# A change to a kernel

A Trainium2 kernel in raw Bass. Each change is traced through the code before it is run; then its result is given, and at the end why.

## The inputs

The reference program's inputs, by name, type and shape:

~~~text
x: float32 [4, 256, 256]
ctx_2048: float32 [4, 1601, 256]
mask_BxSx4224_bf0: bool [4, 256, 528]
L0_attn_w_qkv: float32 [768, 256]
L0_attn_w_out: float32 [256, 256]
L0_xattn_wq: float32 [256, 256]
L0_xattn_wk: float32 [256, 256]
L0_xattn_wv: float32 [256, 256]
L0_xattn_wo: float32 [256, 256]
L0_ffn_w_gate: float32 [1024, 256]
L0_ffn_w_up: float32 [1024, 256]
L0_ffn_w_down: float32 [256, 1024]
L1_attn_Wq: float32 [256, 2048]
L1_attn_Wkvc: float32 [256, 64]
L1_attn_Wkdec: float32 [64, 512]
L1_attn_Wvdec: float32 [64, 512]
L1_attn_Wqrope: float32 [256, 1024]
L1_attn_Wkrope: float32 [64, 256]
L1_attn_Wo: float32 [3072, 256]
L1_xattn_Wq: float32 [256, 256]
L1_xattn_Wg: float32 [256, 256]
L1_xattn_bg: float32 [256]
L1_xattn_Wkv: float32 [512, 256]
L1_xattn_Wo: float32 [256, 256]
L1_ffn_w_gate: float32 [256, 8]
L1_ffn_w1: float32 [8, 256, 512]
L1_ffn_w3: float32 [8, 256, 512]
L1_ffn_w2: float32 [8, 512, 256]
~~~

## The kernel

This version passes the check below. Parts that the changes do not touch are left out, as marked.

~~~python
import numpy as np
import concourse.bass as bass
from concourse import mybir
from contextlib import ExitStack
F32 = mybir.dt.float32
F32R = mybir.dt.float32r
BF16 = mybir.dt.bfloat16
U32 = mybir.dt.uint32
I32 = mybir.dt.int32
ACT = mybir.ActivationFunctionType
ALU = mybir.AluOpType
AX = mybir.AxisListType.X
P = 128
B, S, E = 4, 256, 256
KT = E // P
TPB = S // P
NT = B * TPB
# ... lines 18 to 39 left out
PAIRS = H1 // 2
# ... lines 41 to 77 left out
def build(nc, d, xs, ys, out):
    with ExitStack() as ctx:
# ... lines 80 to 92 left out
            def cut(self, *shape, dt=F32):
                n = int(np.prod(shape))
                words = -(-n // 2) if dt == BF16 else n
                assert self.at + words <= self.words, (self.at, words, self.words)
                v = arena[:, self.base + self.at:self.base + self.at + words]
                self.at += words
                if dt != F32:
                    v = v.bitcast(dt)
                names = " ".join("abcd"[:len(shape)])
                if len(shape) == 1:
                    return v
                return v.rearrange(f"p ({names}) -> p {names}", **dict(zip("abcd", shape)))
        PS = [ctx.enter_context(nc.psum_tensor(f"bank{i}", [P, 512], F32)) for i in range(8)]
# ... lines 106 to 142 left out
        arena = sb("arena", [P, N2 + N1 + N3])
        U2, U1, U3 = Region(0, N2), Region(N2, N1), Region(N2 + N1, N3)
# ... lines 145 to 157 left out
        w_vo = U1.cut(PAIRS, E)
# ... lines 159 to 162 left out
        U1.start(KT * H1 * P + PAIRS * E)
        w_qh = U1.cut(KT, H1, P)
        U1.start(w_qr_at)
        dx = [U1.cut(2, KT, S), U1.cut(2, KT, S)]
        w_f32 = U2.cut(3, 2 * FF)
        U2.start(0)
        w_oh = U2.cut(H1, E)
        qT = U3.cut(2, KT, S)
        kmask = U3.cut(2, KT, 8, S)
        sm = U3.cut(4, 4, P)
        PT = U3.cut(4, 4, P)
        U3.start(0)
        pair = lambda *shape: [U3.cut(*shape), U3.cut(*shape)]
        xq = pair(KT, S)
        xk = pair(KT, S)
        xv = pair(TPB, E)
        prob = U3.cut(KEYS + 1)[:, 0:KEYS]
        probT = pair(CB + TPB, P)
        ek_at = U3.at
        kf_lo = U3.cut(3, 2 * E)
        kf_at = U3.at
        kf_hi = U3.cut(2, 2 * E)
        xo = U3.cut(E)
        xoT = U3.cut(KT, P)
        fr = U3.cut(E)
        fq = U3.cut(NT, E, dt=BF16)
        U3.start(ek_at)
        m1 = U3.cut(KT, E + 2)
        U3.start(kf_at)
        m1T = U3.cut(KT, E)
        U3.start(2560)
        fqT = U3.cut(2, KT, S, dt=BF16)
        sg = U3.cut(2, 512)
        hh = U3.cut(2, FF)
        hr = U3.cut(FF)
        hq = U3.cut(2, FF, dt=BF16)
        hqT = U3.cut(2, FF // P, P, dt=BF16)
        U3.start(0)
        cT = U3.cut(S)
        cR = U3.cut(2, TPB, LAT)
        kg = U3.cut(2, KV1, S)
        qe = U3.cut(3, 2, S)
        dp = U3.cut(6, 3, P)
        dpT = U3.cut(4, 3 * P)
        doT = U3.cut(PAIRS, S)
        w_all = arena[:, 0:NE * EXP_W].rearrange("p (e w) -> p e w", e=NE)
        late = Region(NE * EXP_W, N2 + N1 + N3 - NE * EXP_W)
        eq = late.cut(2, 512)
        qf = late.cut(2, KT, S)
        eat = late.cut(2, KT, S)
        eav = late.cut(2, TPB, E)
        late.start(9984 - (NE * EXP_W - N2 - N1))
        gate = late.cut(B, KT, S)
        router_at = late.at
        late.start(0)
        xg = late.cut(2, E)
        xgT = late.cut(2, KT, P)
        sa = late.cut(FI)
        hs = late.cut(FI)
        hT = late.cut(FM, P)
        yt = late.cut(2, E)
        late.start(router_at)
        rt = late.cut(NT, NE)
        rt2 = late.cut(NT, NE)
        wgt = late.cut(NT, NE)
        slots = late.cut(NT, NE)
        rtop = late.cut(NT)
        rsm = late.cut(NT)
        rsi = late.cut(NT)
        shi = late.cut(NT)
        ssm = late.cut(NT)
        w_lo, w_hi = late.cut(NT), late.cut(NT)
        rcmp = late.cut(TPB, NE, NE)
        rcm2 = late.cut(TPB, NE, NE)
        kept16 = late.cut(NT, NE, dt=BF16)
        before16 = late.cut(P, dt=BF16)
        ones16 = late.cut(P, dt=BF16)
        tok_rows = late.cut(2, NT, dt=U32)
        out_rows = late.cut(2, NT, dt=U32)
        chosen = late.cut(NT, NE)
        etiles = late.cut(NE)
        eends = late.cut(NE)
        eskip = late.cut(NE)
        tcmp = late.cut(TILES, NE)
        tab = late.cut(2, TILES)
        table = late.cut(2, TILES, dt=I32)
# ... lines 249 to 261 left out
        names = """ld_const ld_x ld_xrow ld_attn0 ld_x0 ld_x1 ld_ctxT ld_ctxR ld_ffn ld_lat ld_cbias ld_wq ld_wo ld_out
            const_set ln_var ln_rstd ln_done xT_raw xT_done
# ... lines 264 to 270 left out
            d_t d_t_sb d_o d_o_sb d_y
# ... lines 272 to 276 left out
        G = {n: sem(n) for n in names}
# ... lines 278 to 294 left out
        def _(sp):
            def load(dst, src, s):
                sp.dma_start(dst, src).then_inc(G[s], 16)
# ... lines 298 to 304 left out
                load(w_x0[:, n, :, :], d[f"w_x0_{n}"], "ld_x0")
            def load_ctxT(b):
                load(ctxT[LO], d["ctxT"][b], "ld_ctxT")
            def load_ctxR(b):
                src = d["ctx"][b]
                load(ctxR[LO][:, 0:CB - 1, 0:E], src[0:(CB - 1) * P, :].rearrange("(t p) e -> p t e", p=P), "ld_ctxR")
                load(ctxR[LO][0:CLAST, CB - 1, 0:E], src[(CB - 1) * P:CTX, :], "ld_ctxR")
            load_ctxT(0)
            load_ctxR(0)
            for n in range(5):
                load(w_x1[:, n, :, :], d[f"w_x1_{n}"], "ld_x1")
            load(bg[:, :], d["bg"], "ld_x1")
            for n in range(3):
                load(w_f32[:, n, :], d[f"w_f{n}"], "ld_ffn")
            sp.wait_ge(G["const_set"], 6)
            xs_tiles = xs.rearrange("(t p) e -> p t e", p=P)
            for at in range(0, ROWS // P, NT):
                n = min(NT, ROWS // P - at)
                load(xs_tiles[:, at:at + n, :], zeros.unsqueeze(1).broadcast_to([P, n, E]), "ld_zero")
            load(w_kvc[:, :, :], d["w_kvc"], "ld_lat")
            load(w_ki[:, :, 0:LAT], d["eye4"], "ld_lat")
            load(w_kr[:, :, :], d["w_kr"], "ld_lat")
            load(w_kd[:, :, :], d["w_kd"], "ld_lat")
            load(w_vd[:, :, :], d["w_vd"], "ld_lat")
            load(w_rt[:, :, :], d["w_rt"], "ld_lat")
            for b in range(1, B):
                sp.wait_ge(G["b_s"], 4 * TPB * b)
                sp.wait_ge(G["x_k"], CP * b)
                load_ctxT(b)
                sp.wait_ge(G["b_o"], TPB * b)
                sp.wait_ge(G["x_m1"], CP * b)
                load_ctxR(b)
            sp.wait_ge(G["w_tern"], 3)
            load(w_oh, d["w_oh"], "ld_wo")
            sp.wait_ge(G["b_o"], 2 * B)
            load(w_qT, d["w_qT"], "ld_wq")
            load(w_qr, d["w_qr"], "ld_wq")
            for n in range(NE):
# ... lines 343 to 349 stand in the diff
                row = sp.value_load(table[0:1, 1, bass.ds(i, 1)], min_val=0, max_val=ROWS - P)
                sp.dma_start(xg[:, slot, :], xs[bass.ds(row, P), :]).then_inc(G[f"m_x{slot}"], 16)
            def store_rows(i, slot):
                sp.wait_ge(G["m_y_sb"], i + 1)
                sp.dma_start(ys[bass.ds(i * P, P), :], yt[:, slot, :]).then_inc(G[f"m_st{slot}"], 16)
            def m_step(i, slot, first=False, last=False):
                if not last:
                    sp.wait_ge(G["m_xT"], i + 1)
                    load_rows(i + 2, slot)
                if not first:
                    store_rows(i - 1, 1 - slot)
            sp.wait_ge(G["r_table"], 2)
            sp.wait_ge(G["r_scat"], 16 * TOPK * NT)
            load_rows(0, 0)
            load_rows(1, 1)
            m_step(0, 0, first=True)
            m_step(1, 1)
            m_step(2, 0)
            with sp.Fori(1, TILES // 2 - 1) as h:
                m_step(h * 2 + 1, 1)
                m_step(h * 2 + 2, 0)
            m_step(TILES - 2, 1, last=True)
            m_step(TILES - 1, 0, last=True)
            store_rows(TILES - 1, 0)
            sp.wait_ge(G["m_st0"], 16 * (TILES // 2 + 1))
            sp.wait_ge(G["m_st1"], 16 * (TILES // 2))
            for t in range(NT):
                sp.wait_ge(G["ln_done"], 5 * NT + t + 1)
                sp.dma_start(out[t * P:(t + 1) * P, :], x_row[:, t, :]).then_inc(G["ld_out"], 16)
            sp.wait_ge(G["ld_out"], 16 * NT)
        @block.gpsimd
        def _(pool):
            g = nc.gpsimd
            g.memset(vpad, 0.0).then_inc(G["const_set"], 1)
            g.memset(ones[:, :], 1.0).then_inc(G["const_set"], 1)
            g.memset(magic[:, :], MAGIC).then_inc(G["const_set"], 1)
            g.memset(mhalf[:, :], -0.5).then_inc(G["const_set"], 1)
            pool.wait_ge(G["const_set"], 2)
# ... lines 388 to 394 left out
            def rstd_of(n):
                s = n % 4
                pool.wait_ge(G["ln_var"], n + 1)
# ... lines 398 to 413 left out
            for b in range(B):
                if b > 0:
                    rstd_of(NT + 2 * b - 1)
                for n in range(CP * b, CP * (b + 1)):
                    words = 2 * E if n % CP < CP - 1 else E
                    pool.wait_ge(G["x_kf_hi"], n + 1)
                    low, high = r32(kf_lo[:, n % 3, 0:words]), r32(kf_hi[:, n % 2, 0:words])
                    g.tensor_tensor(low, kf_lo[:, n % 3, 0:words], high.bitcast(F32), ALU.subtract).then_inc(G["x_kf_lo"], 1)
                rstd_of(NT + 2 * b)
            rstd_of(2 * NT - 1)
            def rotate(dst, src, parts, heads, half):
                cos = cst[0:parts, C_COS:C_COS + heads * RH].rearrange("p (h r) -> p h r", h=heads)
                sin = cst[0:parts, C_SIN:C_SIN + heads * RH].rearrange("p (h r) -> p h r", h=heads)
                x1, x2 = src[:, :, 0:RH], src[:, :, RH:RD]
                o1, o2 = dst[:, :, 0:RH], dst[:, :, RH:RD]
                t = w_rot[0:parts, 0:heads, :]
                o, a1, b1, op = ((o1, x1, x2, ALU.subtract), (o2, x2, x1, ALU.add))[half]
                for dst1, p0, p1, f in ((o, a1, cos, ALU.mult), (t, b1, sin, ALU.mult), (o, o, t, op)):
                    g.tensor_tensor(dst1, p0, p1, f).then_inc(G["d_rot"], 1)
                    rots[0] += 1
                    pool.wait_ge(G["d_rot"], rots[0])
            rots = [0]
            pool.wait_ge(G["ld_lat"], 96)
            pool.wait_ge(G["ld_wq"], 32)
            for n in range(NT):
                if n < 2:
                    rotate(w_ki[:, :, LAT:P], w_kr[:, :, :], LAT, KV1, n)
                elif n < 2 + 2 * KT:
                    k, half = divmod(n - 2, 2)
                    rotate(w_qe[:, k, :, LAT:P], w_qr[:, k, :, :], P, H1, half)
                rstd_of(2 * NT + n)
            def norm_p(p):
                for h in (2 * p, 2 * p + 1):
                    pool.wait_ge(G["d_rinv"], h + 1)
                    for j, (a, z) in enumerate(((0, 1), (1, 3))):
                        g.tensor_scalar(dp[:, h % 6, a:z, :], dp[:, h % 6, a:z, :], dri[:, h % 8, j:j + 1], 1.0,
                                        ALU.mult, ALU.mult).then_inc(G["d_norm"], 1)
            for p in range(B * PAIRS + 1):
# ... lines 452 to 458 stand in the diff
                rstd_of(3 * NT + 2 * (B - 1) + t)
            for b in range(B + 2):
                if b < B:
                    for t in range(TPB):
                        rstd_of(4 * NT + 2 * b + t)
                if b >= 2:
                    pool.wait_ge(G["r_rows"], 2 * b - 2)
                for t in range(2 * b - 4, 2 * b - 2) if b >= 2 else ():
                    for c in range(TOPK):
                        g.indirect_dma_start(xs, bass.IndirectOffsetOnAxis(ap=tok_rows[:, c, t:t + 1], axis=0),
                                             x_row[:, t, :], None).then_inc(G["r_scat"], 16)
            pool.wait_ge(G["r_out_rows"], 2)
            pool.wait_ge(G["m_st0"], 16 * (TILES // 2 + 1))
            pool.wait_ge(G["m_st1"], 16 * (TILES // 2))
            for t in range(NT):
                for c, o in enumerate((y_lo, y_hi)):
                    g.indirect_dma_start(o[:, t, :], None, ys,
                                         bass.IndirectOffsetOnAxis(ap=out_rows[:, c, t:t + 1], axis=0)).then_inc(G[y_got[t // 2]], 16)
            for n in range(5 * NT, 6 * NT):
                rstd_of(n)
        @block.scalar
        def _(act):
            a = nc.scalar
            act.wait_ge(G["const_set"], 8)
            def xT_copy(stage, b):
                n = stage * B + b
                act.wait_ge(G["xT_raw"], n + 1)
                a.activation(xT[:, :, b * S:(b + 1) * S], PS_xT[stage][:, :].rearrange("p (k t) -> p k t", k=KT),
                             ACT.Copy).then_inc(G["xT_done"], 1)
            def a_query(b):
                act.wait_ge(G["a_q"], b + 1)
                a.activation(qT[:, b % 2, :, :], PS[5][:, :].rearrange("p (k t) -> p k t", k=KT), ACT.Copy,
                             scale=float(D0) ** -0.5).then_inc(G["a_q_sb"], 1)
            def a_values(b, bank, at, w):
                a.activation(vpad[:, b % 2, w, :].rearrange("p (h c) -> p h c", c=D0P)[:, :, 0:D0],
                             PS[bank][:, at:at + E].rearrange("p (h c) -> p h c", c=D0), ACT.Copy).then_inc(G["a_v_sb"], 1)
            def a_keys1(b, g):
                act.wait_ge(G["a_k1v0"], b + 1)
                for h in range(4 * g, 4 * g + 4):
                    a.activation(kmask[:, b % 2, 1, h, :], PS[5][:, 0:S], ACT.Copy, scale=hmask[:, h:h + 1]).then_inc(G["a_k1_sb"], 1)
            def a_outT(b, f):
# ... lines 500 to 502 left out
                a.activation(oT[:, 2 * f:2 * f + 2, :], PS[7][:, :].rearrange("p (k t) -> p k t", k=2), ACT.Copy).then_inc(G["a_o_sb"], 1)
# ... lines 504 to 507 left out
            for n in range(FILLS * B + 8):
# ... lines 509 to 518 left out
                if 3 <= n < FILLS * B + 3 and n % 2 == 0:
                    act.wait_ge(G["a_pt"], n - 2)
                    a.activation(PT[:, (n - 3) % 4, :, :], PS[4][:, :].rearrange("p (h q) -> p h q", h=4),
                                 ACT.Copy).then_inc(G["a_pt_odd"], 1)
# ... lines 523 to 536 left out
            def hi(out, src, s, **k):
                a.activation(r32(out), src, ACT.Copy, **k).then_inc(G[s], 1)
# ... lines 539 to 557 left out
            def b_oT(u):
                act.wait_ge(G["b_ot"], u + 1)
                a.activation(xoT, PS[7 if u % 2 else 6][:, 0:KT * P].rearrange("p (k t) -> p k t", k=KT),
                             ACT.Copy).then_inc(G["b_ot_sb"], 1)
# ... lines 562 to 587 left out
            for b in range(B):
# ... lines 589 to 609 left out
                a.activation(m1T, PS[6][:, :].rearrange("p (k t) -> p k t", k=KT), ACT.Copy).then_inc(G["x_m1T_sb"], 1)
# ... lines 611 to 624 left out
            def d_folded(t):
                act.wait_ge(G["d_w"], t + 1)
                a.activation(w_qe[:, :, 2 * t:2 * t + 2, 0:LAT],
                             PS[7][:, 0:2 * KT * LAT].rearrange("p (k h c) -> p k h c", k=KT, h=2),
                             ACT.Copy).then_inc(G["d_w_sb"], 1)
                a.activation(w_vo[:, t, :], PS[7][:, 256:256 + E], ACT.Copy).then_inc(G["d_w_sb"], 1)
            def d_latent(b):
                act.wait_ge(G["d_c"], b + 1)
                a.activation(cT[0:LAT, :], PS[7][0:LAT, 0:S], ACT.Copy).then_inc(G["d_c_sb"], 1)
                a.activation(cR[:, b % 2, :, :], PS[7][:, S:S + TPB * LAT].rearrange("p (t c) -> p t c", t=TPB),
                             ACT.Copy).then_inc(G["d_c_sb"], 1)
            def d_keys(b, h):
                act.wait_ge(G["d_k"], 2 * b + h + 1)
                a.activation(kg[:, b % 2, 2 * h:2 * h + 2, :], PS[7][:, :].rearrange("p (h q) -> p h q", h=2), ACT.Copy,
                             scale=SC1).then_inc(G["d_k_sb"], 1)
            def f_rowsT(b):
                act.wait_ge(G["f_qT"], b + 1)
                a.activation(fqT[:, b % 2, :, :], PS[0][:, 0:S].bitcast(BF16).rearrange("p (k t) -> p k t", k=KT),
                             ACT.Copy).then_inc(G["f_qT_sb"], 1)
# ... lines 644 to 655 left out
            for t in range(NT + 1):
                if t > 0:
                    act.wait_ge(G["f_hqT"], t)
                    a.activation(hqT[:, (t - 1) % 2, :, :], PS[5][:, :].bitcast(BF16).rearrange("p (k t) -> p k t", k=FF // P),
                                 ACT.Copy).then_inc(G["f_hqT_sb"], 1)
                if t + 1 < NT:
                    f_gate(t + 1)
                if t < NT:
                    act.wait_ge(G["f_hsc"], t + 1)
                    a.activation(hr, hh[:, t % 2, :], ACT.Identity, scale=fh[:, t % 2, 3:4],
                                 bias=magic[:, :]).then_inc(G["f_hround"], 1)
                if t == 1:
                    f_round(NT - 2)
                    f_round(NT - 1)
                if 0 < t < NT:
                    d_folded(t - 1)
                if t % TPB == 0 and t // TPB + 1 < B:
                    f_rowsT(t // TPB + 1)
                if t >= 3 and t % TPB:
                    xT_copy(1, t // TPB - 1)
            def d_split_x(b):
                if b >= 2:
                    act.wait_ge(G["d_q"], PAIRS * (b - 1))
                hi(dx[HI][:, b % 2, :, :], xT[:, :, b * S:(b + 1) * S], "hi_part")
            def d_split_w(q):
                hi(w_qh[:, :, 2 * q:2 * q + 2, :], w_qe[:, :, 2 * q:2 * q + 2, :], "hi_part")
            d_folded(NT - 1)
            act.wait_ge(G["d_rot"], 6 * (1 + KT))
            act.wait_ge(G["xT_done"], B + 1)
            d_split_x(0)
            d_latent(0)
            act.wait_ge(G["d_w"], NT)
            act.wait_ge(G["d_w_sb"], 2 * NT)
            d_split_w(0)
            d_keys(0, 0)
            xT_copy(1, B - 1)
            act.wait_ge(G["xT_done"], 2 * B)
            d_split_w(1)
            d_keys(0, 1)
# ... lines 695 to 703 stand in the diff
                    d_split_x(b + 1)
                if p + 2 < PAIRS:
                    d_split_w(p + 2)
                if p < NP:
                    for h in (2 * p, 2 * p + 1):
                        for j, (at, z) in enumerate(((0, 1), (1, 3))):
                            if j == 0:
                                act.wait_ge(G["d_max"], 2 * h + 2)
                            a.activation(dp[:, h % 6, at:z, :],
                                         PS[2 + h % 2][:, at * P:z * P].rearrange("p (c k) -> p c k", k=P), ACT.Exp,
                                         bias=dmx[:, h % 8, j:j + 1],
                                         accum_out=dsm[:, h % 8, j:j + 1]).then_inc(G["d_exp"], 1)
                if 2 <= p < NP + 2:
                    for h in (2 * p - 4, 2 * p - 3):
                        act.wait_ge(G["d_t"], h + 1)
                        a.activation(dpT[:, h % 4, :], PS[4 + h % 2][:, 0:3 * P], ACT.Copy).then_inc(G["d_t_sb"], 1)
# ... lines 720 to 726 stand in the diff
                for k in range(KT):
                    a.activation(gate[:, b, k, :], PS[b][:, k * S:(k + 1) * S], ACT.Sigmoid, bias=bg[:, k:k + 1]).then_inc(G["e_sig"], 1)
            def e_exp(b):
                act.wait_ge(G["e_q"], b + 1)
                a.activation(eq[:, b % 2, :], PS[4 + b % 2][:, :], ACT.Exp).then_inc(G["e_exp"], 1)
            def r_tanh(b):
                act.wait_ge(G["r_log"], b + 1)
                a.activation(rt[:, 2 * b:2 * b + 2, :], PS[7][:, 0:TPB * NE].rearrange("p (t e) -> p t e", t=TPB), ACT.Tanh,
                             scale=1.0 / CAP).then_inc(G["r_act"], 1)
            def r_exp(b):
                act.wait_ge(G["r_v"], b + 1)
                a.activation(rt[:, 2 * b:2 * b + 2, :], rt2[:, 2 * b:2 * b + 2, :], ACT.Exp, scale=CAP).then_inc(G["r_exp"], 1)
            for b in range(B - 1):
                e_gate(b)
            xT_copy(2, B - 1)
            e_gate(B - 1)
            e_exp(0)
            for b in range(B + 2):
                if b >= 2:
                    r_exp(b - 2)
                if b + 1 < B:
                    e_exp(b + 1)
                if 1 <= b <= B:
                    xT_copy(3, b - 1)
                    r_tanh(b - 1)
            def m_rows(i, slot, used=None):
                act.wait_ge(G["m_y"], i + 1)
                if used is not None:
                    act.wait_ge(G[f"m_st{slot}"], used)
                a.activation(yt[:, slot, :], PS[4][:, 0:E], ACT.Copy).then_inc(G["m_y_sb"], 1)
            def m_tokens(i, slot):
                act.wait_ge(G["m_xT"], i + 1)
                a.activation(xgT[:, slot, :, :], PS[5][:, 0:KT * P].rearrange("p (k t) -> p k t", k=KT),
                             ACT.Copy).then_inc(G["m_xT_sb"], 1)
            def m_step(i, h, slot, first=False, last=False, used=True):
                act.wait_ge(G["m_g"], i + 1)
                if not first:
                    act.wait_ge(G["m_h"], i)
# ... lines 765 to 780 left out
        def _(dve):
# ... lines 782 to 787 left out
            def ln_begin(n, add):
                s = n % 4
                link(add(res[:, s, :]))
                link(v.bn_stats(stats[:, s, :], res[:, s, :]))
                v.bn_aggr(mv[:, s, :], stats[:, s, :]).then_inc(G["ln_var"], 1)
# ... lines 793 to 797 left out
            def add_rows(bank, at, t):
                return lambda o: v.tensor_tensor(o, PS[bank][:, at:at + E], x_row[:, t, :], ALU.add)
# ... lines 800 to 806 left out
            for n in range(FILLS * B + 8):
# ... lines 808 to 818 left out
                if i == 6 and b > 0:
# ... lines 820 to 822 left out
                    for t in range(TPB):
                        ln_begin(2 * (b - 1) + t, add_rows(5, t * E, 2 * (b - 1) + t))
# ... lines 825 to 878 left out
            def b_ln(u):
                dve.wait_ge(G["b_y"], u + 1)
                ln_begin(NT + u, add_rows(7 if u % 2 else 6, 0, u))
# ... lines 882 to 972 left out
                dve.wait_ge(G["f_hround"], t + 1)
                v.tensor_scalar(hq[:, j, :], hr, MAGIC, QMAX, ALU.subtract, ALU.min).then_inc(G["f_hq"], 1)
            def f_out(t):
                n = 2 * NT + t
                dve.wait_ge(G["f_y"], t + 1)
                ln_begin(n, lambda o: v.scalar_tensor_tensor(out=o, in0=PS[6][:, 0:E], scalar=fh[:, t % 2, 4:5],
                                                             in1=x_row[:, t, :], op0=ALU.mult, op1=ALU.add))
            def d_split_x(b):
                dve.wait_ge(G["hi_part"], 3 * B + (PAIRS + 1 + b if b else 1))
                lo(dx[LO][:, b % 2, :, :], xT[:, :, b * S:(b + 1) * S], dx[HI][:, b % 2, :, :], "lo_part")
            def d_split_w(q):
                dve.wait_ge(G["hi_part"], 3 * B + q + 2)
                pair = w_qe[:, :, 2 * q:2 * q + 2, :]
                lo(pair, pair, w_qh[:, :, 2 * q:2 * q + 2, :], "lo_part")
            for t in range(NT + 1):
                if t < NT:
                    f_hidden(t)
                if t == 0:
                    for n in (NT - 2, NT - 1):
                        ln_end(NT + n)
                    for n in (NT - 2, NT - 1):
                        f_scales(n)
                    f_factors(NT - TPB, NT)
                if t > 0:
                    f_out(t - 1)
                if t < NT:
                    f_hidden_quant(t)
                else:
                    d_split_x(0)
                if t == 1:
                    f_quant(NT - 2)
                    f_quant(NT - 1)
                if t > 0:
                    ln_end(2 * NT + t - 1)
            def d_query(p):
                dve.wait_ge(G["d_q"], p + 1)
                v.tensor_copy(qe[:, p % 3, :, :], PS[1 - p % 2][:, :].rearrange("p (h q) -> p h q", h=2)).then_inc(G["d_q_sb"], 1)
            def d_rinv(p):
# ... lines 1011 to 1020 stand in the diff
            d_query(0)
            for p in range(NP + 1):
                b, q = divmod(p, PAIRS)
                if p + 2 < PAIRS:
                    d_split_w(p + 2)
                if q == 6 and b + 1 < B:
                    d_split_x(b + 1)
                if p + 1 < NP:
                    d_query(p + 1)
                if p < NP:
                    for h in (2 * p, 2 * p + 1):
                        dve.wait_ge(G["d_s"], h + 1)
                        bank = PS[2 + h % 2]
                        v.tensor_reduce(dmx[:, h % 8, 0:1], bank[:, 0:P], AX, ALU.max, negate=True).then_inc(G["d_max"], 1)
# ... lines 1035 to 1046 stand in the diff
                link(v.tensor_reduce(shi[:, at], slots[:, at, :], AX, ALU.max))
                link(v.tensor_reduce(ssm[:, at], slots[:, at, :], AX, ALU.add))
                v.tensor_scalar(o[:, 1, at], shi[:, at], -1.0, None, ALU.add).then_inc(G[s], 1)
                v.scalar_tensor_tensor(out=o[:, 0, at], in0=ssm[:, at], scalar=-1.0, in1=shi[:, at],
                                       op0=ALU.add, op1=ALU.subtract).then_inc(G[s], 1)
            def r_top(b):
                at = slice(2 * b, 2 * b + 2)
                dve.wait_ge(G["r_act"], b + 1)
                link(v.tensor_reduce(rtop[:, at], rt[:, at, :], AX, ALU.max))
                v.tensor_tensor(rt2[:, at, :], rt[:, at, :], each(rtop, at), ALU.subtract).then_inc(G["r_v"], 1)
            def each(x, at):
                return x[:, at].unsqueeze(2).broadcast_to([P, TPB, NE])
            def r_choose(b):
                at = slice(2 * b, 2 * b + 2)
                dve.wait_ge(G["r_exp"], b + 1)
                link(v.tensor_reduce(rsm[:, at], rt[:, at, :], AX, ALU.add))
                link(v.reciprocal(rsi[:, at], rsm[:, at]))
                link(v.tensor_tensor(wgt[:, at, :], rt[:, at, :], each(rsi, at), ALU.mult))
                other = wgt[:, at, :].unsqueeze(2).broadcast_to([P, TPB, NE, NE])
                own = wgt[:, at, :].unsqueeze(3).broadcast_to([P, TPB, NE, NE])
                link(v.tensor_tensor(rcm2, other, own, ALU.is_equal))
                link(v.tensor_tensor(rcm2, rcm2, tri.unsqueeze(1).broadcast_to([P, TPB, NE, NE]), ALU.mult))
                link(v.tensor_tensor(rcmp, other, own, ALU.is_gt))
                link(v.tensor_tensor(rcmp, rcmp, rcm2, ALU.add))
                link(v.tensor_reduce(rt2[:, at, :], rcmp, AX, ALU.add))
                link(v.tensor_scalar(rt2[:, at, :], rt2[:, at, :], float(TOPK), None, ALU.is_lt))
                v.tensor_copy(kept16[:, at, :], rt2[:, at, :]).then_inc(G["r_kept"], 1)
                link(v.tensor_tensor(wgt[:, at, :], wgt[:, at, :], rt2[:, at, :], ALU.mult))
            def r_place(b):
                at = slice(2 * b, 2 * b + 2)
                dve.wait_ge(G["r_count"], b + 1)
                first = cst[:, C_EROW:C_EROW + NE].unsqueeze(1).broadcast_to([P, TPB, NE])
                link(v.tensor_tensor(slots[:, at, :], PS[7][:, TPB * NE:2 * TPB * NE].rearrange("p (t e) -> p t e", t=TPB),
                                     first, ALU.add))
                link(v.tensor_tensor(slots[:, at, :], slots[:, at, :], rt2[:, at, :], ALU.mult))
                pair_rows(tok_rows, at, "r_rows")
            def r_weights():
                every = shi.unsqueeze(2).broadcast_to([P, NT, NE])
                link(v.tensor_tensor(chosen, slots, every, ALU.is_equal))
# ... lines 1086 to 1092 left out
            def e_ln(b):
                dve.wait_ge(G["e_y"], b + 1)
                for t in range(TPB):
                    ln_begin(4 * NT + 2 * b + t, add_rows(3, t * E, 2 * b + t))
# ... lines 1097 to 1186 left out
            for t in range(NT + 1):
                if t < NT:
                    ln_begin(5 * NT + t, add_experts(t))
# ... lines 1190 to 1192 left out
        def _(pe):
            def mm(o, w, x, start=True, stop=True, **k):
                return nc.tensor.matmul(o, w, x, start=start, stop=stop, **k)
            def project(o, w, x):
                for k in range(KT):
                    ins = mm(o, w(k), x(k), start=k == 0, stop=k == KT - 1)
                return ins
            def to_xT(stage, b):
                pe.wait_ge(G["ln_done"], (0, 2, 3, 4)[stage] * NT + 2 * b + 2)
                for k in range(KT):
                    for t in range(TPB):
                        ins = mm(PS_xT[stage][:, k * S + t * P:k * S + (t + 1) * P], x_row[:, 2 * b + t, k * P:(k + 1) * P],
# ... lines 1205 to 1207 left out
            def a_query_key(b):
# ... lines 1209 to 1212 left out
                elif b > 1:
                    pe.wait_ge(G["ln_var"], 2 * (b - 1))
# ... lines 1215 to 1226 left out
            def a_scores(n):
# ... lines 1228 to 1239 left out
                if t == 0:
                    mm(o[:, :], ident16[:, :], mask, stop=False)
                    ins = mm(o[:, :], q[:, 0:P], k[:, :, 0:P], start=False)
                else:
                    for c in range(2):
                        mm(o[c * WIN:(c + 1) * WIN, :], ident16[:, c * WIN:(c + 1) * WIN], mask, stop=False)
                    for c in range(2):
                        ins = mm(o[c * WIN:(c + 1) * WIN, :], q[:, P + c * WIN:P + (c + 1) * WIN],
                                 k[:, :, (c + 1) * WIN:(c + 1) * WIN + P], start=False)
                ins.then_inc(G["a_s"], 1)
            def a_transpose(n):
# ... lines 1251 to 1253 left out
                for h in range(4):
                    ins = mm(PS[3 + n % 2][:, h * P:(h + 1) * P], sm[:, n % 4, h, :], ident, is_transpose=True)
                ins.then_inc(G["a_pt"], 1)
            def a_output(n):
# ... lines 1258 to 1263 left out
                for h in range(4):
                    for w, lo, hi in ((0, 0, P),) if t == 0 else ((1, P, P + WIN), (2, P + WIN, S)):
                        head = (8 * f + 4 * g + h) * D0P
                        ins = mm(PS[7][h * D0P:(h + 1) * D0P, g * S + lo:g * S + hi], vpad[:, b % 2, w, head:head + D0P],
# ... lines 1268 to 1270 left out
            def a_project_out(b):
# ... lines 1272 to 1278 left out
                for t in range(TPB):
                    for k in range(last + 1):
                        ins = mm(PS[5][:, t * E:(t + 1) * E], oT[:, k, t * P:(t + 1) * P], w_o0[:, k, :], start=k == 0, stop=k == last)
# ... lines 1282 to 1316 left out
            def split(o, w, x, start=True, stop=True):
                mm(o, r32(w[HI]), r32(x[HI]), start=start, stop=False)
                mm(o, r32(w[HI]), r32(x[LO]), start=False, stop=False)
                return mm(o, r32(w[LO]), r32(x[HI]), start=False, stop=stop)
# ... lines 1321 to 1359 left out
            def b_transpose(u, c):
# ... lines 1361 to 1366 left out
                for j in range(4 if c < 3 else 3):
                    n = 4 * c + j
                    lo, hi = key_block(n)
                    ins = mm(PS[4 + c % 2][0:hi - lo, j * P:(j + 1) * P], prob[:, lo:hi], ident, is_transpose=True)
# ... lines 1371 to 1388 left out
            def b_outT(u):
# ... lines 1390 to 1392 left out
                for k in range(KT):
                    ins = mm(PS[7 if u % 2 else 6][:, k * P:(k + 1) * P], xo[:, k * P:(k + 1) * P], ident, is_transpose=True)
# ... lines 1395 to 1399 left out
            def x_keys(b):
# ... lines 1401 to 1423 left out
                pe.wait_ge(G["ln_var"], NT + 2 * b)
# ... lines 1425 to 1441 left out
            def x_transpose(b):
                pe.wait_ge(G["x_m1_sb"], 2 * b + 2)
                for k in range(KT):
                    for h in range(KT):
                        ins = mm(PS[6][:, k * S + h * P:k * S + (h + 1) * P], m1[:, h, k * P:(k + 1) * P], ident, is_transpose=True)
# ... lines 1447 to 1453 left out
            def f_transpose(b):
# ... lines 1455 to 1460 left out
                for k in range(KT):
                    for t in range(TPB):
                        ins = mm(o[:, k * S + t * P:k * S + (t + 1) * P], fq[:, TPB * b + t, k * P:(k + 1) * P], ident16[:, :], is_transpose=True)
# ... lines 1464 to 1480 left out
            for b in range(B):
# ... lines 1482 to 1503 left out
                if b < 3:
                    pe.wait_ge(G["w_abs"], b + 1)
                    pe.wait_ge(G["ln_var"], NT + 2 * b + 1)
                    mm(PS[6][:, 0:1], ones[:, :], wabs[:, b:b + 1]).then_inc(G["w_sum"], 1)
# ... lines 1508 to 1511 left out
            def f_hiddenT(t):
# ... lines 1513 to 1518 left out
                for k in range(FF // P):
                    ins = mm(o[:, k * P:(k + 1) * P], hq[:, t % 2, k * P:(k + 1) * P], ident16[:, :], is_transpose=True)
                ins.then_inc(G["f_hqT"], 1)
            def f_down(t):
                pe.wait_ge(G["f_hqT_sb"], t + 1)
                pe.wait_ge(G["ln_var"], 2 * NT - 1 if t == 0 else 2 * NT + t)
                for k in range(FF // P):
                    ins = mm(PS[6][:, 0:E], hqT[:, t % 2, k, :], w_ff[:, 2, k * E:(k + 1) * E], start=k == 0, stop=k == FF // P - 1)
                ins.then_inc(G["f_y"], 1)
            def d_fold(t):
                if t == 0:
# ... lines 1530 to 1532 left out
                    pe.wait_ge(G["ln_var"], 2 * NT)
# ... lines 1534 to 1536 left out
                for k in range(KT):
                    for i in range(2):
                        at = (2 * k + i) * LAT
                        mm(PS[7][:, at:at + LAT], w_qT[:, 2 * t + i, k * P:(k + 1) * P], w_kd[:, g, :])
                for i in range(2):
                    ins = mm(PS[7][i * LAT:(i + 1) * LAT, 256:256 + E], w_vd[:, g, :], w_oh[:, 2 * t + i, :])
                ins.then_inc(G["d_w"], 1)
            def d_latent(b):
                seq = lambda k: xT[:, k, b * S:(b + 1) * S]
                pe.wait_ge(G["xT_done"], B + b + 1)
                if b == 0:
                    pe.wait_ge(G["d_w_sb"], 2 * PAIRS)
                elif b == 1:
                    pe.wait_ge(G["d_k_sb"], 2)
                else:
                    pe.wait_ge(G["ln_var"], 3 * NT + 2 * (b - 1))
# ... lines 1553 to 1557 left out
            def d_keys(b, h):
# ... lines 1559 to 1561 left out
                for i in range(2):
                    ins = mm(PS[7][:, i * S:(i + 1) * S], w_ki[:, 2 * h + i, :], cT[0:LAT, :])
# ... lines 1564 to 1577 left out
            def d_query(p):
                b, q = divmod(p, PAIRS)
# ... lines 1580 to 1586 left out
                pe.wait_ge(G["lo_part"], 3 * B + (PAIRS + 1 + b if b else q + 2))
# ... lines 1588 to 1594 left out
            d_latent(0)
            d_keys(0, 0)
            pe.wait_ge(G["xT_done"], 2 * B - 1)
            to_xT(1, B - 1)
            d_query(0)
            d_keys(0, 1)
            def d_scores(h):
                p, b, g = h // 2, h // H1, (h % H1) // (H1 // KV1)
                pe.wait_ge(G["d_q_sb"], p + 1)
                pe.wait_ge(G["d_k_sb"], 2 * b + 2)
                o = PS[2 + h % 2]
                if h < 2:
                    pe.wait_ge(*((G["f_h"], 2 * NT) if h == 0 else (G["f_sig"], 2 * NT)))
                else:
                    pe.wait_ge(G["d_exp"], 2 * (h - 2) + 2)
                q = qe[:, p % 3, h % 2, :]
                k = kg[:, b % 2, g, :]
                mm(o[:, 0:3 * P], ident16[:, :], cbias[:, :], stop=False)
                mm(o[:, 0:P], q[:, 0:P], k[:, 0:P], start=False, stop=False)
                mm(o[:, P:3 * P], q[:, P:S], k, start=False, stop=True).then_inc(G["d_s"], 1)
            def d_transpose(h):
                pe.wait_ge(G["d_norm"], 2 * h + 2)
                if h < 2:
                    pe.wait_ge(*((G["f_h"], 2 * NT) if h == 0 else (G["f_hqT_sb"], NT)))
                else:
                    pe.wait_ge(G["d_t_sb"], h - 1)
                for c in range(3):
                    ins = mm(PS[4 + h % 2][:, c * P:(c + 1) * P], dp[:, h % 6, c, :], ident, is_transpose=True)
                ins.then_inc(G["d_t"], 1)
            def d_values(p):
                b = p // PAIRS
                pe.wait_ge(G["d_t_sb"], 2 * p + 2)
                if p == 0:
                    pe.wait_ge(G["ln_var"], 3 * NT)
                else:
                    pe.wait_ge(G["d_o_sb"], p)
                for h in (2 * p, 2 * p + 1):
                    o = PS[6][(h % 2) * LAT:(h % 2 + 1) * LAT, :]
# ... lines 1633 to 1660 stand in the diff
                    d_scores(2 * p)
                    d_scores(2 * p + 1)
                if 2 <= p < NP + 2:
                    d_transpose(2 * p - 4)
                    d_transpose(2 * p - 3)
                if 3 <= p < NP + 3:
                    d_values(p - 3)
            def e_feature_rows(bank, b, n, s):
                pe.wait_ge(G["xT_done"], 2 * B + b + 1)
                for f in range(KT):
                    ins = project(PS[bank][:, f * S:(f + 1) * S], lambda k: w_x1[:, n, k, f * P:(f + 1) * P],
                                  lambda k: xT[:, k, b * S:(b + 1) * S])
                ins.then_inc(G[s], 1)
            def e_gate(b):
                if b == 0:
                    pe.wait_ge(G["d_q_sb"], NP)
                elif b == 2:
                    pe.wait_ge(G["d_exp"], 4 * NP)
                e_feature_rows(b, b, 3, "e_g")
            def e_query(b):
                pe.wait_ge(*((G["e_qf"], b - 1) if b >= 2 else (G["d_t_sb"], 2 * NP)))
                e_feature_rows(4 + b % 2, b, 2, "e_q")
            def e_attend(b):
                pe.wait_ge(G["e_qf"], b + 1)
                pe.wait_ge(*((G["e_av"], 2 * b) if b else (G["e_sig"], 4)))
                for t in range(TPB):
                    for f in range(KT):
                        ins = mm(PS[t][:, f * (P + HT):(f + 1) * (P + HT)], qf[:, b % 2, f, t * P:(t + 1) * P], kvd[:, b, f, :])
                    ins.then_inc(G["e_nd"], 1)
            def e_transpose(b):
                pe.wait_ge(G["e_av"], 2 * b + 2)
                pe.wait_ge(*((G["e_at"], b) if b else (G["e_sig"], 6)))
                for k in range(KT):
                    for t in range(TPB):
                        ins = mm(PS[2][:, k * S + t * P:k * S + (t + 1) * P], eav[:, b % 2, t, k * P:(k + 1) * P], ident, is_transpose=True)
                ins.then_inc(G["e_avT"], 1)
            def e_out(b):
                pe.wait_ge(G["e_at"], b + 1)
                pe.wait_ge(*((G["ln_var"], 4 * NT + 2 * b) if b else (G["e_sig"], 8)))
# ... lines 1700 to 1710 left out
            def r_count(b):
# ... lines 1712 to 1718 left out
                for t in range(2 * b, 2 * b + 2):
                    at = TPB * NE + t % 2 * NE
                    o = PS[7][:, at:at + NE]
                    for u in range(t):
                        mm(o, ones16, kept16[:, u, :], start=u == 0, stop=False)
                    ins = mm(o, before16, kept16[:, t, :], start=t == 0)
                if b == B - 1:
                    at = 2 * TPB * NE
                    for t in range(NT):
                        ins = mm(PS[7][:, at:at + NE], ones16, kept16[:, t, :], start=t == 0, stop=t == NT - 1)
# ... lines 1729 to 1731 left out
            pe.wait_ge(G["ln_var"], 4 * NT)
# ... lines 1733 to 1735 left out
            for b in range(B + 2):
# ... lines 1737 to 1742 left out
                if 1 <= b <= B:
                    pe.wait_ge(*((G["xT_done"], 3 * B + b - 1) if b > 1 else (G["d_o_sb"], NP)))
# ... lines 1745 to 1750 left out
            def m_tokens(slot, count):
                pe.wait_ge(G[f"m_x{slot}"], count)
                for k in range(KT):
                    ins = mm(PS[5][:, k * P:(k + 1) * P], xg[:, slot, k * P:(k + 1) * P], ident, is_transpose=True)
# ... lines 1755 to 1759 left out
            def m_hiddenT(i):
                pe.wait_ge(G["m_h"], i + 1)
                for m in range(FM):
                    ins = mm(PS[2][:, m * P:(m + 1) * P], hs[:, m * P:(m + 1) * P], ident, is_transpose=True)
                ins.then_inc(G["m_hT"], 1)
            def m_down(i, e, free=True):
# ... lines 1766 to 1768 left out
                for m in range(FM):
                    at = 2 * KT * FI + m * E
                    ins = mm(PS[4][:, 0:E], hT[:, m, :], w_all[:, bass.ds(e, 1), at:at + E], start=m == 0, stop=m == FM - 1)
# ... lines 1772 to 1838 left out
~~~

## The check

Each version is built for the chip and then run in the instruction-level simulator with its race detector on. The run must end, and the outputs must be finite and agree with the reference within bounds. A version can fail by a data race, a semaphore race, a deadlock, NaN or inf, wrong values, a read of memory that it has not written, or a refusal by the build. The simulator fills memory that was never written with NaN and refuses most reads of bytes that still belong to an earlier tile.

## Change 1, to the kernel above

~~~diff
--- before.py
+++ after.py
@@ -343,7 +343,7 @@
                 if n == 0:
                     sp.wait_ge(G["d_w"], NT)
                 if (n + 1) * EXP_W > N2 >= n * EXP_W:
-                    sp.wait_ge(G["d_y"], B)
+                    sp.wait_ge(G["d_y"], NT)
                     sp.wait_ge(G["d_o"], B * PAIRS)
                 load(w_all[:, n, :], d["w_exp"][:, n, :], "ld_exp")
             def load_rows(i, slot):
@@ -452,7 +452,7 @@
                 b, q = divmod(p, PAIRS)
                 if p > 0:
                     norm_p(p - 1)
-                if q == 5 and b > 0:
+                if q == 6 and b > 0:
                     for t in range(TPB):
                         rstd_of(3 * NT + 2 * (b - 1) + t)
             for t in range(TPB):
@@ -695,9 +695,9 @@
             NP = B * PAIRS
             for p in range(NP + 4):
                 b, q = divmod(p, PAIRS)
-                if q == 4 and b + 1 < B:
+                if q == 5 and b + 1 < B:
                     d_latent(b + 1)
-                if q == 5 and b + 1 < B:
+                if q == 6 and b + 1 < B:
                     d_keys(b + 1, 0)
                     d_keys(b + 1, 1)
                 if q == 6 and b + 1 < B:
@@ -720,7 +720,7 @@
                 if 3 <= p < NP + 3:
                     act.wait_ge(G["d_o"], p - 2)
                     a.activation(doT[:, (p - 3) % PAIRS, :], PS[6][:, 0:S], ACT.Copy).then_inc(G["d_o_sb"], 1)
-                if q == 6 and b > 0:
+                if q == 7 and b > 0:
                     xT_copy(2, b - 1)
             def e_gate(b):
                 act.wait_ge(G["e_g"], b + 1)
@@ -1011,10 +1011,9 @@
                 for h in (2 * p, 2 * p + 1):
                     dve.wait_ge(G["d_exp"], 2 * h + 2)
                     v.reciprocal(dri[:, h % 8, :], dsm[:, h % 8, :]).then_inc(G["d_rinv"], 1)
-            def d_ln(b):
-                dve.wait_ge(G["d_y"], b + 1)
-                for t in range(TPB):
-                    ln_begin(3 * NT + 2 * b + t, add_rows(7, t * E, 2 * b + t))
+            def d_ln(t):
+                dve.wait_ge(G["d_y"], t + 1)
+                ln_begin(3 * NT + t, add_rows(7, t % TPB * E, t))
             NP = B * PAIRS
             d_split_w(0)
             d_split_w(1)
@@ -1035,12 +1034,13 @@
                         v.tensor_reduce(dmx[:, h % 8, 1:2], bank[:, P:3 * P], AX, ALU.max, negate=True).then_inc(G["d_max"], 1)
                 if p > 0:
                     d_rinv(p - 1)
-                if q == 3 and b > 0:
-                    d_ln(b - 1)
-                if q == 5 and b > 0:
+                if q in (3, 4) and b > 0:
+                    d_ln(2 * (b - 1) + q - 3)
+                if q == 6 and b > 0:
                     for t in range(TPB):
                         ln_end(3 * NT + 2 * (b - 1) + t)
-            d_ln(B - 1)
+            d_ln(NT - 2)
+            d_ln(NT - 1)
             for t in range(TPB):
                 ln_end(3 * NT + 2 * (B - 1) + t)
             def pair_rows(o, at, s):
@@ -1633,28 +1633,33 @@
                     mm(o[:, 0:S], cR[:, b % 2, 0, :], dpT[:, h % 4, 0:S], stop=False)
                     ins = mm(o[:, P:S], cR[:, b % 2, 1, :], dpT[:, h % 4, S:3 * P], start=False)
                 ins.then_inc(G["d_o"], 1)
-            def d_out(b):
+            def d_out(t):
+                b = t // TPB
                 pe.wait_ge(G["d_o_sb"], PAIRS * (b + 1))
-                if b > 0:
+                if t % TPB == 0 and b > 0:
                     pe.wait_ge(G["xT_done"], 2 * B + b)
-                for t in range(TPB):
-                    for i in range(PAIRS):
-                        ins = mm(PS[7][:, t * E:(t + 1) * E], doT[:, i, t * P:(t + 1) * P], w_vo[:, i, :], start=i == 0, stop=i == PAIRS - 1)
+                if t % TPB == 1:
+                    pe.wait_ge(G["ln_var"], 3 * NT + t)
+                for i in range(PAIRS):
+                    ins = mm(PS[7][:, t % TPB * E:(t % TPB + 1) * E], doT[:, i, t % TPB * P:(t % TPB + 1) * P], w_vo[:, i, :],
+                             start=i == 0, stop=i == PAIRS - 1)
                 ins.then_inc(G["d_y"], 1)
             pe.wait_ge(G["ld_cbias"], 16)
             NP = B * PAIRS
             for p in range(NP + 4):
                 b, q = divmod(p, PAIRS)
                 if q == 3 and b > 0:
-                    d_out(b - 1)
-                if q == 4 and b + 1 < B:
+                    d_out(2 * (b - 1))
+                if (q == 4 and 0 < b < B) or p == NP + 3:
+                    d_out(2 * (b - 1) + 1)
+                if q == 5 and b + 1 < B:
                     d_latent(b + 1)
                 if p + 1 < NP:
-                    if q == 5 and b + 1 < B:
+                    if q == 6 and b + 1 < B:
                         d_keys(b + 1, 0)
                         d_keys(b + 1, 1)
                     d_query(p + 1)
-                if q == 6 and b > 0:
+                if q == 7 and b > 0:
                     pe.wait_ge(*((G["d_k_sb"], 2 * b + 4) if b + 1 < B else (G["ln_var"], 3 * NT + 2 * b)))
                     to_xT(2, b - 1)
                 if p < NP:
~~~

### Trace

1. The diff, hunk by hunk.
- sp expert loads: the wait on `d_y` goes from `B` (4) to `NT` (8).
- gpsimd: `rstd_of(3 * NT + ...)` moves from q == 5 to q == 6.
- scalar: `d_latent` moves from q 4 to 5 and `d_keys` from 5 to 6 (`cT`, `cR`, `kg`, bank 7, `d_c_sb`, `d_k_sb`).
- scalar: `xT_copy(2, b - 1)` moves from q 6 to 7.
- vector: `d_ln` handles one row tile. It sits at q 3 and 4, `ln_end` at q 6, and two calls follow the loop.
- tensor: `d_out` handles one row tile, with a new `ln_var` wait for odd t. It reads `doT` and `w_vo` and writes half of bank 7. Even tiles run at q 3, odd ones at q 4. Latent, keys and `to_xT` move one pair later.

2. Constants. NT = 8, B = 4 and TPB = 2. `d_folded` fills `w_vo[:, t, :]` for t in 0..7, and the waits `2 * PAIRS` and `2 * NT` name the same total of `d_w_sb`, so PAIRS = 8 and NP = 32. The tensor and scalar loops run p = 0..35; the vector and gpsimd loops run p = 0..32.

3. Does `d_y` reach 8? `d_out` runs with t = 0, 2, 4 at p = 11, 19, 27 and t = 1, 3, 5 at p = 12, 20, 28. At p = 35 (b = 4, q = 3) it runs with t = 6, and the `p == NP + 3` arm gives t = 7. That is eight increments in order, so the sp wait for 8 is reachable and means every `w_vo` read is done.

4. Can the new `ln_var` wait block for ever? `d_out(1)` at p = 12 waits for 25. `ln_begin(24)` in `d_ln(0)` supplies it at vector p = 11, needing `d_y` 1 from `d_out(0)` at tensor p = 11, plus scores and exps of pair 11 or earlier. At the tail `d_out(7)` waits for 31, given by `d_ln(6)`, which needs `d_y` 7 from `d_out(6)`. No cycle arises.

5. Bank 7 between tensor writes and vector reads. `d_out(0)` writes columns 0:256 and `d_ln(0)` reads them. `d_out(1)` writes 256:512 of the same bank only after 25, so the bank is free of the vector read. `d_latent(2)`, now at p = 13, waits for `ln_var` 3*8 + 2 = 26, which `d_ln(1)` at vector p = 12 supplies. `d_ln(1)` itself waits for `d_y` 2. These accesses are ordered.

6. Bank 7 with keys and transpose at q 6 and 7. For b = 1, `to_xT(2, 0)` at p = 15 waits for `d_k_sb` 6, reached by the two copies of `d_keys(2, .)` at scalar p = 14. For b = 3 it waits for `ln_var` 30, reached by `d_ln(5)` at p = 28. It also needs `ln_done` 26 for b = 1, from `ln_end(24)` and `ln_end(25)` at vector p = 14. Those need gpsimd p = 14 after `norm_p(13)`, whose `d_rinv` 28 comes from `d_rinv(13)` earlier in that same vector trip. No cycle. `d_out(2)` at p = 19 then waits for `xT_done` 9, the copy at scalar p = 15. The waits at the start of tensor `d_keys` are left out, so nothing is claimed for them.

7. `cR` and `kg` after the move. `d_latent(2)` writes `cR[:, 0]` at scalar p = 13. Its last batch 0 reader, `d_values(7)`, runs at tensor p = 10, before the matmuls that raise the `d_c` it waits for. `kg` of batch 2 is written at p = 14 and first read by `d_scores(32)` at p = 16 behind `d_k_sb` 6. Both hold.

8. `doT` is the operand whose read moves. It is `U3.cut(PAIRS, S)`, eight slots, one batch deep. Scalar writes it with `a.activation(doT[:, (p - 3) % PAIRS, :], PS[6][:, 0:S], ...)`. At p = 3..10 it fills slots 0..7 with batch 0, so `d_o_sb` is 8. At p = 11 the slot is 8 % 8 = 0 again, now with pair 8, from batch 1. Is every read of batch 0's slot 0 over by then?

9. For `d_out(0)`, yes. That scalar write waits for `d_o` 9, raised by `d_values(8)` at tensor p = 11. `d_out(0)` stands at the head of that trip, and the Trainium skill's TensorE page says matmuls start and complete in program order. So 9 implies that its reads are done.

10. For `d_out(1)`, the order is different. It runs at tensor p = 12, after `d_values(8)`, and reads `doT[:, i, P:2P]` for i = 0..7, slot 0 included. `d_o` 9 therefore says nothing about this read. The scalar copy into slot 0 may run before, during or after it. The old code read both halves at p = 11.

11. Does a wait of `d_out(1)` order it against that copy? `d_o_sb` >= 8 is met by pair 7's copy; pair 8's copy makes 9. `ln_var` >= 25 comes from vector `d_ln(0)`, which waits for `d_y` 1, and the vector trips up to there wait for scores, `d_q`, `hi_part` and exps of pair 11 or earlier. In scalar trip 11 the exps come before the `doT` copy, so they do not cover it. The next tensor wait that does cover it is `d_values(9)`'s `d_o_sb` 9, later in trip 12. In the other direction, the copy waits only for `d_o` 9. Neither direction has an edge.

12. The overlap is exact: `doT[:, 0, P:2P]` on all partitions, written by scalar with `0:S` and read by tensor as the stationary operand. If the copy lands first, tile 1 of batch 0 gets pair 8's output times `w_vo[:, 0, :]`. The same happens for t = 3 at p = 20 (pair 16's copy at scalar p = 19) and for t = 5 at p = 28 (pair 24). For t = 7 there is no pair 32, so the last batch is safe.

13. Remaining places. `ln_begin` uses slot n % 4. Indices 24 and 25 are ended at p = 14, before 28 begins at p = 27, and the two calls after the loop follow in order. `hi_part` and `lo_part` counts do not change. Operand shapes are `[P, P]` and `[P, E]` into a 256-column half bank, all legal.

14. Weighing. The counters and bank 7 hold, and no deadlock appears. The fault is the scalar write of `doT` slot 0 against the odd-tile `d_out` read, first at t = 1. It is unordered on every schedule, so a race detector should report it before any output is compared; wrong values would be the later symptom. The forecast is a data race in SBUF.

Verdict before the run: it fails with a data race (chance of passing: 3 in 100).

### Result

The version failed with a data race.

~~~text
RaceCondition: Single-core race (core 0)
READ(arena) without proper synchronization with prior op WRITE(arena) which is Activation instruction #543, but this READ is only synchronized with Activation instructions through #536.
Prior Instruction I-1943 : ACT Activation wait:S[d_o]>=9 out=[dt.float32@arena_set+27192:[[32568, 128], [1, 256]]] in=[dt.float32@bank6_set:[[512, 128], [1, 256]], 0, 1, 0] func=ActivationFunctionType.Copy  update:S[d_o_sb]++1
Current Instruction I-7648 :  PE Matmult wait:S[ln_var]>=25 out=[dt.float32@bank7_set+256:[[512, 128], [1, 256]]] in=[dt.float32@arena_set+10240:[[32568, 128], [1, 256]], dt.float32@arena_set+27320:[[32568, 128], [1, 128]]] start_tensor_calc=True stop_tensor_calc=False tile_size=(128, 128) tile_position=(0, 0) 
~~~

## Trying a fix

Step 10 found it. The WRITE I-1943 is pair 8's copy into `doT` slot 0 (`d_o` >= 9, start 27192); the READ I-7648 is `d_out(1)`'s first matmul (`ln_var` >= 25), starting 128 elements later. A slot refill needs both tiles' `d_y`.

~~~diff
--- before.py
+++ after.py
@@ -720,4 +720,6 @@
                 if 3 <= p < NP + 3:
                     act.wait_ge(G["d_o"], p - 2)
+                    if q == 3 and b > 0:
+                        act.wait_ge(G["d_y"], TPB * b)
                     a.activation(doT[:, (p - 3) % PAIRS, :], PS[6][:, 0:S], ACT.Copy).then_inc(G["d_o_sb"], 1)
                 if q == 7 and b > 0:
~~~

Before slot 0 is refilled at p = 11, 19 and 27, scalar waits for `d_y` 2, 4 and 6, so both tiles have been read; later slots follow on the same engine. The new risk is deadlock: `d_out(1)` needs `ln_var` 25 from vector trip 11, which needs only exps that scalar issues before the copy. Tensor trip 11 needs `d_o_sb` 8, already given. Left-out waits and a second, hidden fault remain small risks. Chance of passing: 92 in 100.

The patched version passed the check.

The run confirms the added wait, and that it closes no waiting cycle in the simulator; the patched version was not run on a chip. The wait cures the fault. It gives up the copy's overlap with `d_out` of the odd tile. In the forecast, "needs only exps" is false: vector trip 11 also waits for `d_s` 24 and `d_q` 13. An odd `d_out` between `d_scores` and `d_values` of trip q == 3 could also do (not run).

## Why change 1 failed

The refill of a ring slot must be ordered after the last read of it, here by a semaphore raised after that read. `d_o` counts the `d_values` calls, so it vouches only for reads that stand before them in the tensor queue. In the older kernel both tiles were read ahead of `d_values(8)`. The rule comes from the code's waits. The Trainium skill's overview says engines synchronize only through semaphores, so a chip could also multiply overwritten data (not run).

The trace in hindsight. The forecast was right, by the reported cause. Steps 8 to 11 decided it, and step 12 placed the overlap exactly.

One detail in step 11 is false: the vector trips wait for "scores, `d_q`, `hi_part` and exps of pair 11 or earlier". Vector trip 11 calls `d_query(12)` before `d_ln(0)`, and that waits for `d_q` 13, pair 12's query. Step 4's "plus scores and exps of pair 11 or earlier" leaves that wait out. Step 1's "odd ones at q 4" does not hold for t = 7, which runs at p = 35, where q is 3, as step 3 has it. The missing edge stands, as the message confirms.

Step 6 left the first waits of tensor `d_keys` open because they are not printed. The patched version keeps the change's placement of the calls and adds one scalar wait; its pass shows no deadlock or bank 7 fault in the simulator.

To carry over. When a consumer of a ring moves past the producer step that used to follow it, recount the ring: some wait ahead of the refill must cover the moved read, or the ring must be deep enough that the old wait covers it.
